# A change to a kernel

A Trainium2 kernel in Tile for eight cores. Each change is traced through the code before it is run; then its result is given, and at the end why.

## The reference

~~~python
import numpy as np
import jax
import jax.numpy as jnp
def _softmax(x, axis=-1):
    return jax.nn.softmax(x, axis=axis)
def _gelu(x):
    return jax.nn.gelu(x, approximate=True)
def _silu(x):
    return jax.nn.silu(x)
def _sigmoid(x):
    return jax.nn.sigmoid(x)
def _layernorm(x, axis=-1, eps=1e-5):
    m = jnp.mean(x, axis=axis, keepdims=True)
    v = jnp.var(x, axis=axis, keepdims=True)
    return (x - m) / jnp.sqrt(v + eps)
def _scatter_add(tgt, idx, src, axis=0):
    return tgt.at[idx].add(src)
def _segment_sum(src, seg, n):
    return jax.ops.segment_sum(src, seg, n)
kernel_name = 'mk_conv_preact_d1_conv_nchw512_4d1f68'
def setup_float32(seed: int = 0):
    np.random.seed(seed)
    _w = jnp.asarray
    def _rec_inputs():
        import jax
        import jax.numpy as jnp
        _gk = jax.random.key(0)
        x = 7.22e-05 + 1 * jax.random.normal(jax.random.fold_in(_gk, 1), (16, 512, 32, 32), jnp.float32)
        return x
    x = _rec_inputs()
    def _L0_conv_setup():
        import jax, jax.numpy as jnp
        import numpy as np
        NUM_HEADS = 8
        HEAD_SIZE = 64
        N_EMBED = 512
        key = jax.random.key(0)
        ks = jax.random.split(key, 6)
        B, C, H, W = (16, N_EMBED, 32, 32)
        x = jax.random.normal(ks[0], (B, C, H, W), dtype=jnp.float32)
        s = 1.0 / np.sqrt(N_EMBED)
        Wq = jax.random.normal(ks[1], (NUM_HEADS, N_EMBED, HEAD_SIZE), dtype=jnp.float32) * s
        Wk = jax.random.normal(ks[2], (NUM_HEADS, N_EMBED, HEAD_SIZE), dtype=jnp.float32) * s
        Wv = jax.random.normal(ks[3], (NUM_HEADS, N_EMBED, HEAD_SIZE), dtype=jnp.float32) * s
        Wproj = jax.random.normal(ks[4], (NUM_HEADS * HEAD_SIZE, N_EMBED), dtype=jnp.float32) * s
        bproj = jax.random.normal(ks[5], (N_EMBED,), dtype=jnp.float32) * 0.01
        return {'x': x, 'Wq': Wq, 'Wk': Wk, 'Wv': Wv, 'Wproj': Wproj, 'bproj': bproj}
    _L0_conv_all = _L0_conv_setup()
    _L0_conv_in = {k: v for k, v in _L0_conv_all.items() if k in ('Wq', 'Wk', 'Wv', 'Wproj', 'bproj', )}
    del _L0_conv_all
    return {
        "x": x,
        "L0_conv_Wq": _L0_conv_in["Wq"],
        "L0_conv_Wk": _L0_conv_in["Wk"],
        "L0_conv_Wv": _L0_conv_in["Wv"],
        "L0_conv_Wproj": _L0_conv_in["Wproj"],
        "L0_conv_bproj": _L0_conv_in["bproj"],
    }
def reference_float32(x, L0_conv_Wq, L0_conv_Wk, L0_conv_Wv, L0_conv_Wproj, L0_conv_bproj):
    import jax
    import jax.numpy as jnp
    def _L0_conv_ref(x, Wq, Wk, Wv, Wproj, bproj):
        import jax, jax.numpy as jnp
        import numpy as np
        NUM_HEADS = 8
        HEAD_SIZE = 64
        N_EMBED = 512
        B, C, H, W = x.shape
        T = H * W
        xs = jnp.reshape(x, (B, T, C))
        q = jnp.einsum('btc,hcd->bhtd', xs, Wq)
        k = jnp.einsum('btc,hcd->bhtd', xs, Wk)
        v = jnp.einsum('btc,hcd->bhtd', xs, Wv)
        scale = 1.0 / jnp.sqrt(jnp.asarray(HEAD_SIZE, dtype=x.dtype))
        scores = jnp.einsum('bhtd,bhsd->bhts', q, k) * scale
        att = jax.nn.softmax(scores, axis=-1)
        out = jnp.einsum('bhts,bhsd->bhtd', att, v)
        out = jnp.transpose(out, (0, 2, 1, 3)).reshape(B, T, -1)
        out = out @ Wproj + bproj
        return jnp.reshape(out, (B, C, H, W))
    def _gn(v, G=32, eps=1e-5):
        B_, C_, H_, W_ = v.shape
        g = v.reshape(B_, G, C_ // G, H_, W_)
        m = jnp.mean(g, axis=(2, 3, 4), keepdims=True)
        s = jnp.var(g, axis=(2, 3, 4), keepdims=True)
        return ((g - m) / jnp.sqrt(s + eps)).reshape(v.shape)
    def _ln_c(v, eps=1e-6):
        m = jnp.mean(v, axis=1, keepdims=True)
        s = jnp.var(v, axis=1, keepdims=True)
        return (v - m) / jnp.sqrt(s + eps)
    def _ln_t(v, eps=1e-5):
        m = jnp.mean(v, axis=-1, keepdims=True)
        s = jnp.var(v, axis=-1, keepdims=True)
        return (v - m) / jnp.sqrt(s + eps)
    def _to_tokens(v):
        B_, C_, H_, W_ = v.shape
        return v.reshape(B_, C_, H_ * W_).transpose(0, 2, 1)
    def _from_tokens(t, like):
        B_, C_, H_, W_ = like.shape
        return t.transpose(0, 2, 1).reshape(B_, C_, H_, W_)
    x = x + _L0_conv_ref(_gn(x), L0_conv_Wq, L0_conv_Wk, L0_conv_Wv, L0_conv_Wproj, L0_conv_bproj)
    return x
_drawn_inputs = setup_float32
def setup_float32(seed=0):
    import zlib
    import numpy as np
    out = dict(_drawn_inputs(seed))
    spreads = {}
    factors = {'L0_conv_bproj': 5.544}
    for name, (base, spread) in spreads.items():
        noise = np.random.default_rng([zlib.crc32(name.encode()), seed]).standard_normal(out[name].shape)
        drawn = base * np.exp(spread * noise) if base else spread * noise
        out[name] = jnp.asarray(drawn.astype(out[name].dtype))
    for name, factor in factors.items():
        out[name] = (out[name] * factor).astype(out[name].dtype)
    return out
def setup_inputs():
    return {k: jnp.asarray(v).astype(jnp.bfloat16) for k, v in setup_float32(0).items()}
def reference(**inputs):
    out = reference_float32(**{k: v.astype(jnp.float32) for k, v in inputs.items()})
    return jax.tree.map(lambda v: v.astype(jnp.bfloat16), out)
~~~

## The kernel

This version passes the check below.

~~~python
import concourse.tile as tile
import concourse.bass as bass
from concourse import mybir
from concourse.libnrt import PhysicalAddress, logical_to_physical_core_id
from concourse.kernels.custom_comms.operand import get_peer_info
from concourse.masks import make_identity
bf = mybir.dt.bfloat16
f32 = mybir.dt.float32
ALU = mybir.AluOpType
ACTF = mybir.ActivationFunctionType
ENG = mybir.EngineType
B_LOC, T, C, H, D, P = 2, 1024, 512, 8, 64, 128
TC = 256
NPAIR = H // 2
SCALE = 0.125
def input_shard_spec():
    return {}
def _core(arm, r):
    base = arm.logical - arm.logical % 8
    phys = logical_to_physical_core_id((base + r) % 128, arm.node_id_4)
    return PhysicalAddress.from_phys(phys, node_id=arm.node_id_4)
def kernel(tc, ins, outs):
    nc = tc.nc
    out = outs[0].rearrange("b c h w -> b (c h w)").rearrange("b (t c) -> b t c", c=C)
    x = ins["x"].rearrange("b c h w -> b (c h w)").rearrange("b (t c) -> b t c", c=C)
    wq, wk, wv = (ins[f"L0_conv_W{n}"].rearrange("h (p j) d -> p h (j d)", j=4) for n in "qkv")
    wp = ins["L0_conv_Wproj"].rearrange("(k p) c -> p k c", p=P)
    bias = ins["L0_conv_bproj"][:]
    rounds = [(u, 0, 2) for u in range(7)] + [(7, 0, 1), (7, 1, 1)]
    gat = [nc.dram_tensor(f"gat{i}", [8, nt * P * C], bf) for i, (u, t0, nt) in enumerate(rounds)]
    pid = nc.sync.partition_id()
    with tc.sbuf_pool(name="const", bufs=1) as cp, \
         tc.sbuf_pool(name="big", bufs=1) as bp, \
         tc.sbuf_pool(name="work", bufs=2) as wkp, \
         tc.psum_pool(name="ps", bufs=2) as psp:
        ident = cp.tile([P, P], bf, name="ident")
        make_identity(nc, ident[:])
        blk = cp.tile([P, P], f32, name="blk")
        nc.vector.memset(blk[:], 0.0)
        for g in range(4):
            nc.vector.memset(blk[g * 32:(g + 1) * 32, g * 32:(g + 1) * 32], 1.0 / 32)
        mhalf = cp.tile([P, 8], f32, name="mhalf")
        nc.gpsimd.memset(mhalf[:], -0.5)
        xs = [bp.tile([P, 8, C], bf, name=f"xs{b}") for b in range(2)]
        w_sb = {}
        for nme in "kqv":
            w_sb[nme] = cp.tile([P, H, 4, D], bf, name=f"w{nme}")
        wp_sb = cp.tile([P, 4, C], bf, name="wp")
        bias_sb = cp.tile([P, C], bf, name="bias")
        def load_x(b, q, eng):
            eng.dma_start(
                out=xs[b][:, 2 * q:2 * q + 2, :],
                in_=x[bass.ds(pid * 2 + b, 1), q * 256:(q + 1) * 256, :].rearrange("o (a p) c -> p (o a) c", p=P))
        def load_w(nme, src, h0, h1, eng):
            eng.dma_start(out=w_sb[nme][:, h0:h1].rearrange("p h j d -> p h (j d)"), in_=src[:, h0:h1, :])
        for q in range(4):
            load_x(0, q, nc.sync)
        load_w("k", wk, 0, 2, nc.scalar)
        load_w("q", wq, 0, 2, nc.scalar)
        load_w("k", wk, 2, 8, nc.sync)
        load_w("q", wq, 2, 8, nc.sync)
        load_w("v", wv, 0, 8, nc.sync)
        for q in range(4):
            load_x(1, q, nc.sync)
        nc.sync.dma_start(out=wp_sb[:], in_=wp)
        nc.sync.dma_start(out=bias_sb[:], in_=bias.partition_broadcast(P))
        w2 = {nme: cp.tile([P, NPAIR, 4, 2, D], bf, name=f"w2{nme}") for nme in "kq"}
        def repack(nme, p, eng):
            src = w_sb[nme][:, 2 * p:2 * p + 2].rearrange("q h j d -> q j h d")
            if eng is nc.scalar:
                eng.copy(w2[nme][:, p], src)
            else:
                eng.tensor_copy(w2[nme][:, p], src)
        xT = [bp.tile([P, 4, T], bf, name=f"xT{b}") for b in range(2)]
        qT = [bp.tile([P, NPAIR, T], bf, name=f"qT{b}") for b in range(2)]
        kT = [bp.tile([P, NPAIR, T], bf, name=f"kT{b}") for b in range(2)]
        V = [bp.tile([P, 8, H, D + 1], bf, name=f"V{b}") for b in range(2)]
        xb = xs
        ys = [bp.tile([P, 2, C], bf, name=f"y{u}") for u in range(8)]
        for b in range(2):
            nc.gpsimd.memset(V[b][:, :, :, D:D + 1], 1.0)
        xn_tiles = {}
        def gn(b, tiles):
            n = len(tiles)
            mv = wkp.tile([P, n, 2], f32, name="mv")
            for k, i in enumerate(tiles):
                st = wkp.tile([P, 6], f32, name="st")
                nc.vector.bn_stats(st[:], xs[b][:, i, :])
                nc.vector.bn_aggr(mv[:, k, :], st[:])
            m2 = wkp.tile([P, n], f32, name="m2")
            nc.vector.tensor_mul(m2[:], mv[:, :, 0], mv[:, :, 0])
            nc.vector.tensor_add(mv[:, :, 1], mv[:, :, 1], m2[:])
            gps = psp.tile([P, n, 2], f32, name="gen")
            nc.tensor.matmul(gps[:], blk[:], mv[:], start=True, stop=True)
            gm = wkp.tile([P, n, 2], f32, name="gm")
            nc.vector.tensor_copy(gm[:], gps[:])
            ve = wkp.tile([P, n], f32, name="ve")
            nc.vector.tensor_mul(ve[:], gm[:, :, 0], gm[:, :, 0])
            nc.vector.tensor_sub(ve[:], gm[:, :, 1], ve[:])
            nc.vector.tensor_scalar(ve[:], ve[:], 0.0, 1e-5, ALU.max, ALU.add)
            rs = wkp.tile([P, n], f32, name="rs")
            nc.gpsimd.tensor_tensor(rs[:], ve[:], mhalf[:, 0:n], ALU.pow)
            nb = wkp.tile([P, n], f32, name="nb")
            nc.vector.scalar_tensor_tensor(nb[:], gm[:, :, 0], -1.0, rs[:], ALU.mult, ALU.mult)
            for k, i in enumerate(tiles):
                xn = wkp.tile([P, C], bf, name="xn", bufs=8)
                nc.vector.tensor_scalar(xn[:], xs[b][:, i, :], rs[:, k:k + 1], nb[:, k:k + 1], ALU.mult, ALU.add)
                xn_tiles[b, i] = xn
        def XT(b, i, act=False):
            ps = psp.tile([P, 4, P], bf, name="gen")
            xn = xn_tiles[b, i]
            for j in range(4):
                nc.tensor.transpose(ps[:, j, :], xn[:].rearrange("t (p j) -> t j p", j=4)[:, j, :], ident[:])
            dst = xT[b][:, :, i * P:(i + 1) * P]
            if act:
                nc.scalar.copy(dst, ps[:])
            else:
                nc.vector.tensor_copy(dst, ps[:])
        def QK(which, b, p, n):
            ps = psp.tile([P, 512], f32, name="gen")
            for j in range(4):
                nc.tensor.matmul(ps[:], w2[which][:, p, j].rearrange("q h d -> q (h d)"), xT[b][:, j, n * 512:(n + 1) * 512],
                                 start=(j == 0), stop=(j == 3))
            dst = (qT if which == "q" else kT)[b]
            nc.vector.tensor_copy(dst[:, p, n * 512:(n + 1) * 512], ps[:])
        def VP(b, s):
            ps = psp.tile([P, H, D], f32, name="gen")
            for j in range(4):
                nc.tensor.matmul(ps[:], xT[b][:, j, s * P:(s + 1) * P], w_sb["v"][:, :, j, :],
                                 start=(j == 0), stop=(j == 3))
            nc.vector.tensor_copy(V[b][:, s, :, 0:D], ps[:])
        e_tiles = {}
        o_sb = {}
        def S(u, p, jj):
            b, c = divmod(u, 4)
            if jj == 0:
                e_tiles[u, p] = wkp.tile([P, 2, 8, TC], bf, name="e", bufs=7)
            e = e_tiles[u, p]
            sc = psp.tile([P, 2, 512], f32, name="sc")
            for k in range(2):
                st = 2 * jj + k
                for hh in range(2):
                    nc.tensor.matmul(sc[:, hh, k * TC:(k + 1) * TC],
                                     kT[b][hh * D:(hh + 1) * D, p, st * P:(st + 1) * P],
                                     qT[b][hh * D:(hh + 1) * D, p, c * TC:(c + 1) * TC], start=True, stop=True)
            nc.scalar.activation(e[:, :, 2 * jj:2 * jj + 2, :], sc[:].rearrange("p h (k t) -> p h k t", k=2),
                                 ACTF.Exp, scale=SCALE)
        o_ps = {}
        def AV(u, p, tt, hh):
            b, c = divmod(u, 4)
            if (tt, hh) == (0, 0):
                o_ps[u, p] = psp.tile([P, 2, 2, D + 1], f32, name="o")
            if u not in o_sb:
                o_sb[u] = wkp.tile([P, 2, C], bf, name="O", bufs=7)
            o = o_ps[u, p]
            e = e_tiles[u, p]
            for s in range(8):
                nc.tensor.matmul(o[:, tt, hh, :], e[:, hh, s, tt * P:(tt + 1) * P], V[b][:, s, 2 * p + hh, :],
                                 start=(s == 0), stop=(s == 7))
            if (tt, hh) == (1, 1):
                r = wkp.tile([P, 2, 2], f32, name="r")
                nc.vector.reciprocal(r[:], o[:, :, :, D])
                nc.vector.tensor_mul(o_sb[u][:, :, p * P:(p + 1) * P].rearrange("t a (h d) -> t a h d", h=2),
                                     o[:, :, :, 0:D], r[:].unsqueeze(3).to_broadcast([P, 2, 2, D]))
        oT = {}
        def OT(u, tt):
            ps = psp.tile([P, 4, P], bf, name="gen")
            for k in range(4):
                nc.tensor.transpose(ps[:, k, :], o_sb[u][:, tt, k * P:(k + 1) * P], ident[:])
            t = wkp.tile([P, 4, P], bf, name="oT", bufs=4)
            nc.vector.tensor_copy(t[:], ps[:])
            oT[u, tt] = t
        def PJ(u, tt):
            b, c = divmod(u, 4)
            ps = psp.tile([P, C], f32, name="gen")
            for k in range(4):
                nc.tensor.matmul(ps[:], oT[u, tt][:, k, :], wp_sb[:, k, :], start=(k == 0), stop=(k == 3))
            nc.vector.tensor_add(ys[u][:, tt, :], ps[:], xb[b][:, 2 * c + tt, :])
        def make_xb(b):
            nc.gpsimd.tensor_tensor(xb[b][:], xs[b][:], bias_sb[:].unsqueeze(1).to_broadcast([P, 8, C]), ALU.add)
        fill = []
        def add(deadline, earliest, cost, fn):
            fill.append([deadline, earliest, len(fill), cost, fn])
        for p in range(1, 4):
            for n in range(2):
                add(4 * p - 1, 0, 1.05, lambda p=p, n=n: QK("k", 0, p, n))
            add(4 * p - 1, 0, 1.05, lambda p=p: QK("q", 0, p, 0))
        for s in range(8):
            add(18 + s // 4, 0, 1.05, lambda s=s: VP(0, s))
        for p in range(4):
            add(32 + 4 * p - 2, 0, 1.05, lambda p=p: QK("q", 0, p, 1))
        for i in range(8):
            add(30 + i, 16, 0.27, lambda i=i: XT(1, i))
        for p in range(4):
            for n in range(2):
                add(64 + 4 * p - 2, 30, 1.05, lambda p=p, n=n: QK("k", 1, p, n))
            add(64 + 4 * p - 2, 30, 1.05, lambda p=p: QK("q", 1, p, 0))
            add(96 + 4 * p - 2, 30, 1.05, lambda p=p: QK("q", 1, p, 1))
        for s in range(8):
            add(62 + s // 2, 30, 1.05, lambda s=s: VP(1, s))
        for u in range(8):
            for p in range(4):
                k0 = max(u * 16 + p * 4 + 4 + 2, 21 + p if u == 0 else 0, 67 if u == 4 else 0)
                for tt in range(2):
                    for hh in range(2):
                        add(k0 + 10, k0, 0.27, lambda u=u, p=p, tt=tt, hh=hh: AV(u, p, tt, hh))
            k0 = u * 16 + 16 + 4
            dl = {0: 84, 1: 94, 2: 104, 3: 112, 4: 118, 5: 122, 6: 128, 7: 140}[u]
            for tt in range(2):
                add(dl, k0, 0.27, lambda u=u, tt=tt: OT(u, tt))
            for tt in range(2):
                add(dl, k0, 1.05, lambda u=u, tt=tt: PJ(u, tt))
        fill.sort(key=lambda it: (it[0], it[2]))
        with tc.manual_schedule(engines={ENG.PE, ENG.DVE, ENG.Activation}):
            repack("k", 0, nc.scalar)
            repack("q", 0, nc.scalar)
            for p in range(1, 4):
                repack("k", p, nc.gpsimd)
                repack("q", p, nc.gpsimd)
            gn(0, [0, 1, 2, 3])
            gn(0, [4, 5, 6, 7])
            for i in range(8):
                XT(0, i, act=(i % 2 == 1))
            QK("k", 0, 0, 0)
            QK("q", 0, 0, 0)
            QK("k", 0, 0, 1)
            NS = 128
            budget = 0.0
            for k in range(NS):
                u, rem = divmod(k, 16)
                p, jj = divmod(rem, 4)
                S(u, p, jj)
                if k == 8:
                    make_xb(0)
                if k == 14:
                    gn(1, list(range(8)))
                    make_xb(1)
                left = sum(it[3] for it in fill if it[1] < 128) / (NS - k)
                budget += left
                i = 0
                while i < len(fill):
                    it = fill[i]
                    if it[1] <= k and (budget > 0 or it[0] <= k + 1):
                        fill.pop(i)
                        it[4]()
                        budget -= it[3]
                        i = 0
                    elif it[0] <= k + 1 and it[1] > k:
                        i += 1
                    elif budget <= 0:
                        break
                    else:
                        i += 1
            while fill:
                fill.pop(0)[4]()
        with tc.collective(replica_groups=[list(range(8))], shared_outs=[g[:] for g in gat], sems=len(rounds)) as cc:
            for arm in tc.SwitchCoreId([ENG.Pool], n=512):
                rank = arm.logical % 8
                if rank == 0:
                    cc.wait_entry_barrier(synchronizes=[gat[0][:]])
                    for i in range(len(rounds)):
                        tot = sum(bin(get_peer_info(_core(arm, s), arm.pa).peer_dma_mask).count("1") for s in range(1, 8))
                        cc.wait_inc(cc.sems[i], tot, acquire=[gat[i][:]])
                else:
                    pr = get_peer_info(arm.pa, _core(arm, 0))
                    for i, (u, t0, nt) in enumerate(rounds):
                        cc.remote_dma(gat[i][rank].rearrange("(a p c) -> p a c", p=P, c=C), ys[u][:, t0:t0 + nt, :],
                                      remote_sem=cc.sems[i], pid=pr.peer_pid, routing_id=pr.peer_routing_id,
                                      dma_engine_mask=pr.peer_dma_mask)
        is0 = pid == 0
        outr = out.rearrange("(s b) t c -> b s (t c)", b=2)
        for i, (u, t0, nt) in enumerate(rounds):
            b, c = divmod(u, 4)
            lo = (c * TC + t0 * P) * C
            n = nt * P * C
            nc.sync.dma_start(out=out[b, c * TC + t0 * P:c * TC + (t0 + nt) * P, :].rearrange("(a p) c -> p a c", p=P),
                              in_=ys[u][:, t0:t0 + nt, :], cond=is0)
            nc.sync.dma_start(out=outr[b, 1:8, lo:lo + n].rearrange("s (p f) -> p s f", p=P),
                              in_=gat[i][1:8, :].rearrange("s (p f) -> p s f", p=P), cond=is0)
~~~

## The check

Each version is built for the chip and then run in the instruction-level simulator with its race detector on. The run must end, and the outputs must be finite and agree with the reference within bounds. A version can fail by a data race, a semaphore race, a deadlock, NaN or inf, wrong values, a read of memory that it has not written, or a refusal by the build. The simulator fills memory that was never written with NaN and refuses most reads of bytes that still belong to an earlier tile. Tile gives a tile its slot at its first write; tiles of one tag take their slots in the order in which the code first writes them, while other ready work may be reordered; a deadlock over slots is found when the kernel is built.

## Change 1, to the kernel above

~~~diff
--- before.py
+++ after.py
@@ -55,8 +55,8 @@
             eng.dma_start(out=w_sb[nme][:, h0:h1].rearrange("p h j d -> p h (j d)"), in_=src[:, h0:h1, :])
         for q in range(4):
             load_x(0, q, nc.sync)
-        load_w("k", wk, 0, 2, nc.scalar)
-        load_w("q", wq, 0, 2, nc.scalar)
+        load_w("k", wk, 0, 2, nc.sync)
+        load_w("q", wq, 0, 2, nc.sync)
         load_w("k", wk, 2, 8, nc.sync)
         load_w("q", wq, 2, 8, nc.sync)
         load_w("v", wv, 0, 8, nc.sync)
@@ -80,32 +80,67 @@
         for b in range(2):
             nc.gpsimd.memset(V[b][:, :, :, D:D + 1], 1.0)
         xn_tiles = {}
-        def gn(b, tiles):
-            n = len(tiles)
-            mv = wkp.tile([P, n, 2], f32, name="mv")
-            for k, i in enumerate(tiles):
-                st = wkp.tile([P, 6], f32, name="st")
-                nc.vector.bn_stats(st[:], xs[b][:, i, :])
-                nc.vector.bn_aggr(mv[:, k, :], st[:])
-            m2 = wkp.tile([P, n], f32, name="m2")
-            nc.vector.tensor_mul(m2[:], mv[:, :, 0], mv[:, :, 0])
-            nc.vector.tensor_add(mv[:, :, 1], mv[:, :, 1], m2[:])
-            gps = psp.tile([P, n, 2], f32, name="gen")
-            nc.tensor.matmul(gps[:], blk[:], mv[:], start=True, stop=True)
-            gm = wkp.tile([P, n, 2], f32, name="gm")
-            nc.vector.tensor_copy(gm[:], gps[:])
-            ve = wkp.tile([P, n], f32, name="ve")
-            nc.vector.tensor_mul(ve[:], gm[:, :, 0], gm[:, :, 0])
-            nc.vector.tensor_sub(ve[:], gm[:, :, 1], ve[:])
-            nc.vector.tensor_scalar(ve[:], ve[:], 0.0, 1e-5, ALU.max, ALU.add)
-            rs = wkp.tile([P, n], f32, name="rs")
-            nc.gpsimd.tensor_tensor(rs[:], ve[:], mhalf[:, 0:n], ALU.pow)
-            nb = wkp.tile([P, n], f32, name="nb")
-            nc.vector.scalar_tensor_tensor(nb[:], gm[:, :, 0], -1.0, rs[:], ALU.mult, ALU.mult)
-            for k, i in enumerate(tiles):
+        class GN:
+            def __init__(self, b, act_tiles=()):
+                self.b, self.act_tiles = b, act_tiles
+                self.mv = cp.tile([P, 8, 2], f32, name=f"mv{b}")
+                self.m2 = cp.tile([P, 8], f32, name=f"m2{b}")
+                if act_tiles:
+                    nc.vector.memset(self.m2[:], 0.0)
+                self.st = {}
+            def stats(self, i):
+                self.st[i] = wkp.tile([P, 6], f32, name="st", bufs=4)
+                nc.vector.bn_stats(self.st[i][:], xs[self.b][:, i, :])
+            def aggr(self, i):
+                nc.vector.bn_aggr(self.mv[:, i, :], self.st[i][:])
+            def act_stats(self, i):
+                t = wkp.tile([P, C], bf, name="junk")
+                nc.scalar.activation(t[:], xs[self.b][:, i, :], ACTF.Identity, scale=1.0 / C,
+                                     accum_out=self.mv[:, i, 0:1])
+                t = wkp.tile([P, C], bf, name="junk")
+                nc.scalar.activation(t[:], xs[self.b][:, i, :], ACTF.Square, scale=float(C) ** -0.5,
+                                     accum_out=self.mv[:, i, 1:2])
+            def sq(self):
+                for lo, hi in self.runs():
+                    nc.vector.tensor_mul(self.m2[:, lo:hi], self.mv[:, lo:hi, 0], self.mv[:, lo:hi, 0])
+            def runs(self):
+                idx = [i for i in range(8) if i not in self.act_tiles]
+                out = []
+                for i in idx:
+                    if out and out[-1][1] == i:
+                        out[-1][1] = i + 1
+                    else:
+                        out.append([i, i + 1])
+                return out
+            def mm(self):
+                self.ps = psp.tile([P, 8, 2], f32, name="gen")
+                nc.tensor.matmul(self.ps[:], blk[:], self.mv[:], start=True, stop=False, skip_group_check=True)
+                nc.tensor.matmul(self.ps[:, :, 1], blk[:], self.m2[:], start=False, stop=True, skip_group_check=True)
+            def fin(self, step):
+                if step == 0:
+                    self.gm = wkp.tile([P, 8, 2], f32, name="gm")
+                    nc.vector.tensor_copy(self.gm[:], self.ps[:])
+                elif step == 1:
+                    self.ve = wkp.tile([P, 8], f32, name="ve")
+                    nc.vector.scalar_tensor_tensor(self.ve[:], self.gm[:, :, 0], -1.0, self.gm[:, :, 0], ALU.mult, ALU.mult)
+                elif step == 2:
+                    nc.vector.tensor_add(self.ve[:], self.ve[:], self.gm[:, :, 1])
+                elif step == 3:
+                    nc.vector.tensor_scalar(self.ve[:], self.ve[:], 0.0, 1e-5, ALU.max, ALU.add)
+                elif step == 4:
+                    self.rs = wkp.tile([P, 8], f32, name="rs")
+                    nc.scalar.activation(self.rs[:], self.ve[:], ACTF.Ln)
+                    nc.scalar.activation(self.rs[:], self.rs[:], ACTF.Exp, scale=-0.5)
+                elif step == 5:
+                    self.nb = wkp.tile([P, 8], f32, name="nb")
+                    nc.vector.scalar_tensor_tensor(self.nb[:], self.gm[:, :, 0], -1.0, self.rs[:], ALU.mult, ALU.mult)
+            def norm(self, i, eng):
                 xn = wkp.tile([P, C], bf, name="xn", bufs=8)
-                nc.vector.tensor_scalar(xn[:], xs[b][:, i, :], rs[:, k:k + 1], nb[:, k:k + 1], ALU.mult, ALU.add)
-                xn_tiles[b, i] = xn
+                if eng is nc.scalar:
+                    nc.scalar.activation(xn[:], xs[self.b][:, i, :], ACTF.Identity, bias=self.nb[:, i:i + 1], scale=self.rs[:, i:i + 1])
+                else:
+                    eng.tensor_scalar(xn[:], xs[self.b][:, i, :], self.rs[:, i:i + 1], self.nb[:, i:i + 1], ALU.mult, ALU.add)
+                xn_tiles[self.b, i] = xn
         def XT(b, i, act=False):
             ps = psp.tile([P, 4, P], bf, name="gen")
             xn = xn_tiles[b, i]
@@ -190,14 +225,14 @@
         for p in range(4):
             add(32 + 4 * p - 2, 0, 1.05, lambda p=p: QK("q", 0, p, 1))
         for i in range(8):
-            add(30 + i, 16, 0.27, lambda i=i: XT(1, i))
+            add(36 + i, 31 + i, 0.27, lambda i=i: XT(1, i))
         for p in range(4):
             for n in range(2):
-                add(64 + 4 * p - 2, 30, 1.05, lambda p=p, n=n: QK("k", 1, p, n))
-            add(64 + 4 * p - 2, 30, 1.05, lambda p=p: QK("q", 1, p, 0))
-            add(96 + 4 * p - 2, 30, 1.05, lambda p=p: QK("q", 1, p, 1))
+                add(64 + 4 * p - 2, 46, 1.05, lambda p=p, n=n: QK("k", 1, p, n))
+            add(64 + 4 * p - 2, 46, 1.05, lambda p=p: QK("q", 1, p, 0))
+            add(96 + 4 * p - 2, 46, 1.05, lambda p=p: QK("q", 1, p, 1))
         for s in range(8):
-            add(62 + s // 2, 30, 1.05, lambda s=s: VP(1, s))
+            add(62 + s // 2, 46, 1.05, lambda s=s: VP(1, s))
         for u in range(8):
             for p in range(4):
                 k0 = max(u * 16 + p * 4 + 4 + 2, 21 + p if u == 0 else 0, 67 if u == 4 else 0)
@@ -205,20 +240,36 @@
                     for hh in range(2):
                         add(k0 + 10, k0, 0.27, lambda u=u, p=p, tt=tt, hh=hh: AV(u, p, tt, hh))
             k0 = u * 16 + 16 + 4
-            dl = {0: 84, 1: 94, 2: 104, 3: 112, 4: 118, 5: 122, 6: 128, 7: 140}[u]
+            dl = {0: 56, 1: 68, 2: 80, 3: 90, 4: 100, 5: 110, 6: 122, 7: 140}[u]
             for tt in range(2):
                 add(dl, k0, 0.27, lambda u=u, tt=tt: OT(u, tt))
             for tt in range(2):
                 add(dl, k0, 1.05, lambda u=u, tt=tt: PJ(u, tt))
         fill.sort(key=lambda it: (it[0], it[2]))
         with tc.manual_schedule(engines={ENG.PE, ENG.DVE, ENG.Activation}):
-            repack("k", 0, nc.scalar)
-            repack("q", 0, nc.scalar)
+            warm = wkp.tile([P, 1], f32, name="warm")
+            nc.scalar.activation(warm[:], mhalf[:, 0:1], ACTF.Square)
+            nc.scalar.activation(warm[:], warm[:], ACTF.Ln)
+            g0 = GN(0, act_tiles=(3, 5, 7))
+            dv = [0, 1, 2, 4, 6]
+            for k, i in enumerate(dv):
+                g0.stats(i)
+                if k > 0:
+                    g0.aggr(dv[k - 1])
+            for i in g0.act_tiles:
+                g0.act_stats(i)
+            g0.aggr(dv[-1])
+            g0.sq()
+            g0.mm()
+            for st in range(6):
+                g0.fin(st)
+            for i in range(8):
+                g0.norm(i, nc.scalar if i in (2, 5) else nc.gpsimd if i in (3, 7) else nc.vector)
+            repack("k", 0, nc.vector)
+            repack("q", 0, nc.vector)
             for p in range(1, 4):
                 repack("k", p, nc.gpsimd)
                 repack("q", p, nc.gpsimd)
-            gn(0, [0, 1, 2, 3])
-            gn(0, [4, 5, 6, 7])
             for i in range(8):
                 XT(0, i, act=(i % 2 == 1))
             QK("k", 0, 0, 0)
@@ -232,8 +283,21 @@
                 S(u, p, jj)
                 if k == 8:
                     make_xb(0)
-                if k == 14:
-                    gn(1, list(range(8)))
+                if k == 3:
+                    g1 = GN(1)
+                if 4 <= k < 20 and k % 2 == 0:
+                    g1.stats((k - 4) // 2)
+                if 4 <= k < 20 and k % 2 == 1:
+                    g1.aggr((k - 5) // 2)
+                if k == 20:
+                    g1.sq()
+                if k == 21:
+                    g1.mm()
+                if 22 <= k < 28:
+                    g1.fin(k - 22)
+                if 28 <= k < 36:
+                    g1.norm(k - 28, nc.gpsimd)
+                if k == 36:
                     make_xb(1)
                 left = sum(it[3] for it in fill if it[1] < 128) / (NS - k)
                 budget += left
~~~

### Trace

1. The hunks in diff order.
 - `load_w("k"/"q", ..., 0, 2)`: queue moves from `nc.scalar` to `nc.sync`; same `w_sb` bytes.
 - `gn` becomes class `GN`: tiles `mv{b}`, `m2{b}` in `cp`; tags `st` (bufs 4), `junk`, `gm`, `ve`, `rs`, `nb`, `xn` (bufs 8); one `gen` PSUM tile with two matmuls; Ln/Exp replaces pow.
 - `XT(1,i)`: earliest 31+i, deadline 36+i. b=1 QK/VP: earliest 46.
 - `dl` for OT/PJ: u=0..7 now 56, 68, 80, 90, 100, 110, 122, 140.
 - Prologue: `warm`, `g0`, repack on vector, norms spread over three engines.
 - Main loop: `g1` steps at k=3..35, `make_xb(1)` at k=36.

2. Weight loads. The bytes and shapes are the same and `repack` still reads `w_sb` after them. Only the queue differs, and Tile generates the semaphores. Closed.

3. Statistics. For DVE tiles, `bn_aggr` puts mean and variance in `mv[:, i, :]`. For tiles 3, 5, 7, Identity with scale 1/512 summed gives the mean, and Square with scale 512^-0.5 summed gives E[x²]. `runs()` for b=0 gives [0,3], [4,5], [6,7], so `m2` is mean² there and 0 at 3, 5, 7 from the memset. For b=1 `runs()` is [0,8], so all of `m2` is written without a memset. Every element of `mv` is written before `mm`. Accumulator columns are fp32, so bf16 `junk` does not round them. Closed.

4. PSUM. The first matmul has start=True over `[P, 8, 2]` and sets the written bits on all 16 columns. The second, start=False, hits only `ps[:, :, 1]`, where the bits are set, so it adds blk·m2. By the Trainium skill's PSUM page a matmul without `first_mm` accumulates where the bit is set. PE writes land in issue order. Column 1 becomes the group's E[x²]. Closed.

5. `fin`: ve = -mean², plus E[x²], max 0, plus 1e-5, so Ln sees a positive number; Exp with scale -0.5 gives the inverse root. `warm` is Square(-0.5)=0.25, then Ln, from `mhalf`, which the Pool memset writes. `norm` is x·rs+nb on each engine, all operands in SBUF, so Pool never touches PSUM. Closed.

6. Can the `gen` tile of `g1` block PE and DVE? It is written at k=21 and copied by `fin(0)` at k=22, before that trip's fills. Running the budget: the fills with earliest < 128 cost 101.37, so about 0.79 per trip. At k=18 the VP items of deadline 19 are forced and the budget is about -2.88. Then -2.12 (19), -1.34 (20), -0.56 (21). No fill runs at k=21, so nothing takes `gen` in between. Closed.

7. Does the `e` ring (7) still turn? `e` number 7 is first written at k=28 and needs AV(0,0) on the fixed PE order before S(30). At k=24 the budget is about 0.75 and three AV(0,0) pieces run; the fourth runs at k=25. AV(0,1) ends at k=26, before it is needed. In steady state AV number m is forced by k=4m+15, while its slot is needed around 4m+30. Closed.

8. XT and b=1. `norm(i)` of b=1 is issued at k=28+i, and XT(1,i) no sooner than 31+i, so `xn_tiles[1,i]` exists. XT(1,7) is forced by k=42; QK and VP of b=1 begin at 46. `make_xb(1)` overwrites `xs[1]` in place at k=36, after `norm(7)` at k=35. Closed.

9. The new `dl`: does OT(u) always follow AV(u,3)? AV(u,3) has earliest 16u+18 and deadline 16u+28 for u>0; AV(0,3) has 24 and 34.
 - u=0: 34 against 56. u=1: 44 against 68. u=2: 60 against 80. u=3: 76 against 90. u=4: 92 against 100. u=5: 108 against 110. All sort with AV first.
 - u=6: AV(6,3) has earliest 114 and deadline 124; OT(6) has earliest 116 and deadline 122. OT sorts first.
 - u=7: 140 against 140; AV was added first, so it sorts first.
 The old 128 for u=6 was above 124.

10. Can AV(6,3) still run first, at k=114 or 115, before OT(6) becomes eligible? That needs a positive budget there. Cumulative cost by deadline is 52.44 at 65, 55.59 at 66, 59.31 at 68, 62.46 at 70, 66.69 at 74, 71.49 at 80. Pace up to k=64 supplies only about 51, so the budget is about -1.3.
 - k=65: +0.78, forced QK 3.15, about -3.7. k=67: AV(3,1) and OT/PJ(1) forced, about -5.9. k=69: -7.7. k=73: -9.2, remaining 34.68.
 - `left` is now only remaining/(128-k), about 0.65, and later forced work eats it: k=79 about -10.0; k=89 about -8.1; k=99 about -9.2; k=109 (OT/PJ(5) forced) about -9.7 with 10.2 remaining.
 - k=111: AV(6,0) forced, -9.7. k=114: -7.8. k=115: AV(6,1) forced, -8.2.
 The budget stays far below zero, so only forced items run.

11. Follow it. At k=119 AV(6,2) is forced (deadline 120). At k=121 the test `it[0] <= k + 1` is 122 <= 122, so OT(6,0), OT(6,1), PJ(6,0) and PJ(6,1) run. AV(6,3) with deadline 124 is forced only at k=123. So `nc.tensor.transpose(ps[:, k, :], o_sb[u][:, tt, k * P:(k + 1) * P], ident[:])` for k=3 reads `o_sb[6][:, tt, 384:512]`. Those columns are written only by the `tensor_mul` at (tt,hh)=(1,1) of AV(6,3), which the code issues afterwards. The tile has its slot from AV(6,0), so the name resolves and no Python error arises. Tile orders the late write after the read, which makes no race of it.

12. What do those bytes hold? Tag `O` has seven slots. If tile 6 takes the seventh, its columns 384..511 were never written and hold NaN. If it takes a slot freed by an earlier O tile, they still belong to that tile. Both are refused reads. Were the read let through, NaN would reach `ps`, which feeds `ys[6]` by way of `oT`.

13. Weighing. The normalization, PSUM accumulation, slot rings and in-place bias add all close. The deadline 122 for u=6, below AV(6,3)'s 124, puts a read ahead of its producer, decided by the Python order and so certain on every schedule. The forecast is a read of bytes that this tile never had written; NaN in the output is the lesser alternative.

Verdict before the run: it reads memory that it has not written, or goes out of bounds (chance of passing: 4 in 100).

### Result

The version produced NaN or inf.

~~~text
concourse.bass_interp.WorkerFailure: Worker process crashed during simulation: 1 (exit code 1), 2 (exit code 1), 3 (exit code 1), 4 (exit code 1), 5 (exit code 1), 6 (exit code 1), 7 (exit code 1), 8 (exit code 1)
Worker 1 raised bass_rust.NonfiniteError: gen_2580 has 16384 nan elements, 25%
(The other workers' errors are in this exception's `raised`, and on stderr.)
~~~

## Trying a fix

Steps 9 to 11 found this. `gen_2580` has 65536 elements, the size of an `OT` tile `[P, 4, P]`; its 16384 NaN elements, 25%, are one block, k=3, from unwritten `o_sb[6]` columns. `OT` for u=6 must sort behind AV(6,3)'s 124; its `dl` of 122 does not.

~~~diff
--- before.py
+++ after.py
@@ -241,5 +241,5 @@
                         add(k0 + 10, k0, 0.27, lambda u=u, p=p, tt=tt, hh=hh: AV(u, p, tt, hh))
             k0 = u * 16 + 16 + 4
-            dl = {0: 56, 1: 68, 2: 80, 3: 90, 4: 100, 5: 110, 6: 122, 7: 140}[u]
+            dl = {0: 56, 1: 68, 2: 80, 3: 90, 4: 100, 5: 110, 6: 126, 7: 140}[u]
             for tt in range(2):
                 add(dl, k0, 0.27, lambda u=u, tt=tt: OT(u, tt))
~~~

With 126, AV(6,3) at 124 sorts first, becomes eligible first and is forced at k=123; OT and PJ of u=6 follow by k=125, ahead of AV(7,0) at 128. Nothing before k=121 moves, and no tile is added. The other `dl` values already sort behind their AV. The remaining risk is an error that the crash hid, in the last trips or in the values from Ln and Exp, which seems small. Chance of passing: 90 in 100.

The patched version passed the check.

The pass bears out that 126 in place of 122 puts OT and PJ of u=6 behind AV(6,3); the patched version was not run on a chip. The patch cures the order at its source. It gives up part of the change, the pull of u=6 from 128 to 122, but keeps two of those six steps. The sort still knows no producers: u=7, at 140 on both sides, rests on the order of the `add` calls.

## Why change 1 failed

The deciding rule is in the code: inside `manual_schedule` the Python call order becomes PE order, a read waits only for writes that the code issues before it, and `fill.sort(key=lambda it: (it[0], it[2]))` sorts by deadline without dependencies. Before the change u=6 was protected only by its `dl` of 128, above the 124 of AV(6,3).

On a chip the harm is real: the same order projects leftover SBUF bytes into `ys[6]`, which goes to the output.

The trace in hindsight. Steps 9 to 11 decided it: deadlines 122 against 124, earliest 116, and a negative budget. Their recount holds: 101.37 total cost, 10.2 left after k=109, and forced trips 111, 115, 119, 121, 123.

Step 12 is false in "Both are refused reads": here the transpose read the never-written bytes as NaN and was not refused. Step 13 is false in "NaN in the output is the lesser alternative": NaN is what was reported, already in a `gen` tile. The result settles step 12's open choice: the bytes were never written, not another tile's.

To carry over. When a change lowers a deadline in a filler list sorted by deadline alone, compare each consumer's deadline with that of its last producer, for every u, and on a tie the order of the `add` calls. Where the consumer sorts first, check whether the budget lets the producer run early; where it sorts last, check that it does not become eligible before the producer.
